# A change to a kernel

A Trainium2 kernel in raw Bass. Each change is traced through the code before it is run; then its result is given, and at the end why.

## The inputs

The reference program's inputs, by name, type and shape:

~~~text
L0_attn_x: float32 [16, 256, 128]
L0_attn_gamma: float32 [1, 1, 128]
L0_attn_beta: float32 [1, 1, 128]
L0_attn_w_qkv: float32 [128, 384]
L0_attn_w_out: float32 [128, 128]
L0_attn_b_out: float32 [128]
L0_ffn_gate_w: float32 [8, 128]
L0_ffn_w1: float32 [8, 128, 128]
L0_ffn_w2: float32 [8, 128, 128]
L0_ffn_w3: float32 [8, 128, 128]
L0_ffn_sw1: float32 [128, 128]
L0_ffn_sw2: float32 [128, 128]
L0_ffn_sw3: float32 [128, 128]
L0_ffn_expert_bias: float32 [8]
L1_attn_Wq: float32 [128, 1024]
L1_attn_Wk: float32 [128, 1024]
L1_attn_Wv: float32 [128, 1024]
L1_attn_Wo: float32 [1024, 128]
L1_attn_Kq: float32 [16, 64, 64]
L1_attn_Kk: float32 [16, 64, 64]
L1_ffn_Wqkv: float32 [6, 128, 3072]
L1_ffn_q_scale: float32 [6, 64]
L1_ffn_k_scale: float32 [6, 64]
L1_ffn_Wo: float32 [6, 1024, 128]
L1_ffn_ln_g: float32 [6, 128]
L1_ffn_ln_b: float32 [6, 128]
L1_ffn_W1: float32 [6, 128, 682]
L1_ffn_b1: float32 [6, 682]
L1_ffn_W2: float32 [6, 341, 128]
L1_ffn_b2: float32 [6, 128]
~~~

## The kernel

This version passes the check below. Parts that the changes do not touch are left out, as marked.

~~~python
from contextlib import ExitStack
import numpy as np
import concourse.bass as bass
from concourse import mybir
F32 = mybir.dt.float32
F32R = mybir.dt.float32r
BF16 = mybir.dt.bfloat16
I32 = mybir.dt.int32
ACT = mybir.ActivationFunctionType
ALU = mybir.AluOpType
AX = mybir.AxisListType
P = 128
D = 128
NBLK = 32
NSEQ = 16
SEQ = 256
H = 16
HD = 64
INNER = H * HD
PAIRS = H // 2
DEPTH = 6
WIN = 32
FH = 341
FT = [(0, 128), (128, 128), (256, 85)]
# ... lines 25 to 31 stand in the diff
def norm_stats(nc, ctx, X, tag, residual=None):
    def sb(name, shape):
        return ctx.enter_context(nc.sbuf_tensor(name + tag, shape, F32))
    mean = sb("mean", [P, NBLK])
    rstd = sb("rstd", [P, NBLK])
    with ExitStack() as inner:
        def sem(name):
            return inner.enter_context(nc.semaphore(name + tag))
        st = inner.enter_context(nc.sbuf_tensor("lst" + tag, [P, NBLK, 6], F32))
        mv = inner.enter_context(nc.sbuf_tensor("lmv" + tag, [P, NBLK, 2], F32))
        ve = inner.enter_context(nc.sbuf_tensor("lve" + tag, [P, NBLK], F32))
        half = inner.enter_context(nc.sbuf_tensor("lhalf" + tag, [P, NBLK], F32))
        half_set = sem("half_set")
        with_residual = sem("with_residual")
        stats = sem("stats")
        means = sem("means")
        kept = sem("kept")
        powered = sem("powered")
        block = inner.enter_context(nc.Block())
        parts = [slice(0, NBLK // 2), slice(NBLK // 2, NBLK)]
        @block.vector
        def _(dve):
            dve.memset(half[:], -0.5).then_inc(half_set, 1)
            if residual is not None:
                for part in parts:
                    dve.tensor_tensor(X[:, part], X[:, part], residual[:, part], ALU.add).then_inc(with_residual, 1)
            for a, part in enumerate(parts):
                if residual is not None:
                    dve.wait_ge(with_residual, a + 1)
# ... lines 61 to 68 left out
                dve.tensor_scalar(ve[:, part], mv[:, part, 1], EPS_LN, None, ALU.add).then_inc(kept, 1)
# ... lines 70 to 78 left out
def norm_stage(nc, X, tag, residual=None, keep=None):
    with ExitStack() as ctx:
        mean, rstd = norm_stats(nc, ctx, X, tag, residual)
        applied = ctx.enter_context(nc.semaphore("applied" + tag))
# ... lines 83 to 95 left out
def linear_stage(nc, X, c, w):
    with ExitStack() as ctx:
        def sb(name, shape, dt=F32):
            return ctx.enter_context(nc.sbuf_tensor(name, shape, dt))
        counters = []
        def sem(name):
            counters.append(ctx.enter_context(nc.semaphore(name)))
            return counters[-1]
        def psum(name):
            return ctx.enter_context(nc.psum_tensor(name, [P, 512], F32))
# ... lines 106 to 124 left out
        oT = sb("a_oT", [P, GS, SEQ])
# ... lines 126 to 129 left out
        loaded = ctx.enter_context(nc.semaphore("a_loaded"))
        normed = sem("a_normed")
# ... lines 132 to 150 left out
        def _(sp):
# ... lines 152 to 157 left out
            sp.dma_start(bout[:], w["b_out"].rearrange("(o d) -> o d", o=1).to_broadcast([P, D])).then_inc(loaded, 16)
# ... lines 159 to 161 left out
        def _(pe):
            pe.wait_ge(loaded, LOADED)
            with pe.Fori(0, NSEQ // GS) as g:
                for u in range(GS):
                    pe.wait_ge(normed, count(2 * GS * g + 2 * u + 2))
# ... lines 167 to 224 left out
        def _(act):
            act.wait_ge(loaded, LOADED)
            with act.Fori(0, NSEQ // GS) as g:
# ... lines 228 to 231 left out
                for u in range(GS):
# ... lines 233 to 235 left out
                    act.activation(q[:, u], K[u % 2][:, SEQ:2 * SEQ], ACT.Copy).then_inc(q_drained, 1)
                for u in range(GS):
                    act.wait_ge(turn_full, count(2 * GS * g + GS + u + 1))
                    act.activation(ket[:, u], A[u % 2][:, 0:SEQ], ACT.Copy).then_inc(turn_drained, 1)
                for u in range(GS):
                    act.wait_ge(o_full, count(GS * g + u + 1))
                    act.activation(oT[:, u], R[u % 2][:, 0:SEQ], ACT.Copy).then_inc(o_drained, 1)
        @block.vector
        def _(dve):
            dve.wait_ge(loaded, LOADED)
            with dve.Fori(0, NSEQ // GS) as g:
                dve.wait_ge(turn_full, count(2 * GS * g))
                for u in range(2 * GS):
                    b = 2 * GS * g + u
                    dve.tensor_scalar(xn[:, u], X[:, bass.ds(b, 1), :].rearrange("p o d -> p (o d)"),
                                      mean[:, bass.ds(b, 1)], rstd[:, bass.ds(b, 1)],
                                      ALU.subtract, ALU.mult).then_inc(normed, 1)
# ... lines 253 to 269 left out
                for u in range(GS):
                    dve.wait_ge(y_full, count(GS * g + u + 1))
                    x = X[:, bass.ds(2 * GS * g + 2 * u, 2), :]
                    dve.scalar_tensor_tensor(out=x, in0=x, scalar=2.0,
                                             in1=R[u % 2][:, 0:SEQ].rearrange("p (k d) -> p k d", k=2),
                                             op0=ALU.mult, op1=ALU.add).then_inc(y_summed, 1)
                    dve.wait_ge(y_summed, count(GS * g + u + 1))
                    dve.tensor_tensor(x, x, bout[:, None, :].to_broadcast([P, 2, D]), ALU.add).then_inc(y_added, 1)
                dve.wait_ge(y_added, count(GS * g + GS))
def expert_stage(nc, X, c, w):
    NE = 8
    with ExitStack() as ctx:
        def sb(name, shape, dt=F32):
            return ctx.enter_context(nc.sbuf_tensor(name, shape, dt))
        counters = []
        def sem(name):
            counters.append(ctx.enter_context(nc.semaphore(name)))
            return counters[-1]
        def psum(name):
            return ctx.enter_context(nc.psum_tensor(name, [P, 512], F32))
# ... lines 290 to 301 left out
        first = sb("e_first", [P, NBLK])
# ... lines 303 to 315 left out
        loaded = ctx.enter_context(nc.semaphore("e_loaded"))
# ... lines 317 to 330 left out
        mixed = sem("e_mixed")
# ... lines 332 to 356 left out
        def _(pe):
# ... lines 358 to 371 left out
            with pe.Fori(0, NI) as i:
                turn_x(NI + i)
                for s in range(UN + 4):
# ... lines 375 to 389 left out
                    if s >= 4:
# ... lines 391 to 399 left out
                        pe.matmul(ob[k % 2][:, 0:P], ggT[:, r % 2], w2[:, e], start=(e == 0),
                                  stop=(e == NE)).then_inc(mixed, 1)
        @block.scalar
        def _(act):
            def take_x(i):
                act.wait_ge(x_turned, count(i + 1))
                act.activation(xT[:].rearrange("p k t -> p (k t)"), xb[:], ACT.Copy).then_inc(x_ready, 1)
# ... lines 407 to 414 left out
            with act.Fori(0, NI) as i:
                take_x(NI + i)
                act.wait_ge(coeffs, count(2 * i + 2))
                for s in range(UN + 3):
# ... lines 419 to 424 left out
                    if s >= 3:
# ... lines 426 to 428 left out
                        if r >= 2:
                            act.wait_ge(mixed, count(u - 1))
# ... lines 431 to 497 left out
def feature_stage(nc, X, c, w):
    with ExitStack() as ctx:
        def sb(name, shape, dt=F32):
            return ctx.enter_context(nc.sbuf_tensor(name, shape, dt))
        counters = []
        def sem(name):
            counters.append(ctx.enter_context(nc.semaphore(name)))
            return counters[-1]
        def psum(name, n=512):
            return ctx.enter_context(nc.psum_tensor(name, [P, n], F32))
# ... lines 508 to 520 left out
        V = sb("g_V", [P, 2, 2, H, HD + 1])
        qT = sb("g_qT", [P, 2, H, SEQ])
        kT = sb("g_kT", [P, 2, H, SEQ])
        at = sb("g_at", [P, 2, 3 * P])
        zs = sb("g_zs", [P, 2, 4])
        zr = sb("g_zr", [P, 2, 4])
        on = sb("g_on", [P, 2, H, HD])
        oT = sb("g_oT", [P, PAIRS, SEQ])
# ... lines 529 to 531 left out
        acc = [psum("g_acc0"), psum("g_acc1")]
# ... lines 533 to 540 left out
        proj_drained = sem("g_proj_drained")
# ... lines 542 to 552 left out
        mixed = sem("g_mixed")
        z_kept = sem("g_z_kept")
        z_recip = sem("g_z_recip")
        head_out = sem("g_head_out")
# ... lines 557 to 574 left out
        def _(pe):
# ... lines 576 to 598 left out
            def scores(n, par, h, first):
                N = n * H + h
                if h == 0:
                    pe.wait_ge(turn_kept, count(n * F_TURN + F_TURN))
                    pe.wait_ge(proj_drained, count(n * F_PROJ + F_PROJ))
                if not (first and h < 2):
                    pe.wait_ge(masked, count(N - 1))
# ... lines 606 to 609 left out
            def mix(n, par, h, first=False):
                N = n * H + h
                pe.wait_ge(masked, count(N + 1))
                if h % 2 == 0 and not (first and h < 4):
                    pe.wait_ge(head_out, count(n * PAIRS + h // 2 - 1))
                a, o = at[:, h % 2], (h % 2) * 130
                bank = acc[h // 2 % 2]
                pe.matmul(bank[:, o:o + 65], a[:, 0:P], V[:, par, 0, h], start=True, stop=True)
                pe.matmul(bank[:, o + 65:o + 130], a[:, P:SEQ], V[:, par, 0, h], start=True, stop=False)
                pe.matmul(bank[:, o + 65:o + 130], a[:, SEQ:SEQ + P], V[:, par, 1, h],
                          start=False, stop=True).then_inc(mixed, 1)
            def turn_out(n, q):
                pe.wait_ge(head_out, count(n * PAIRS + 2 * q + 2))
# ... lines 623 to 638 left out
            def heads(n, par, first=False, ahead=2):
                for h in range(H):
                    scores(n, par, h, first)
                    if ahead >= 1:
                        project(n + 1, h)
                    if ahead >= 2:
                        project(n + 2, h - H)
                    if ahead >= 1:
                        turn_features(n + 1, h)
                    if ahead >= 2:
                        turn_features(n + 2, h - H)
                    if h >= F_MIX_LAG:
                        mix(n, par, h - F_MIX_LAG, first)
                    elif not first:
                        mix(n - 1, 1 - par, h + H - F_MIX_LAG)
                    if h in F_OUT_TURN_STEPS:
                        turn_out(n, F_OUT_TURN_STEPS.index(h))
                    if h + H in F_OUT_TURN_STEPS and not first:
                        turn_out(n - 1, F_OUT_TURN_STEPS.index(h + H))
                    if h in F_OUT_STEPS and not first:
                        out_product(n - 1, F_OUT_STEPS.index(h))
# ... lines 660 to 689 left out
        def _(act):
# ... lines 691 to 697 left out
            def project(n, par, step, first=False):
                for slot in [i for i, at_step in enumerate(F_PROJ_STEPS) if at_step == step]:
# ... lines 700 to 711 left out
                    t.then_inc(proj_drained, 1)
# ... lines 713 to 715 left out
            def drain_out(n, q):
# ... lines 717 to 719 left out
                act.activation(oT[:, 2 * q:2 * q + 2], tur[:].rearrange("p (r t) -> p r t", t=SEQ),
                               ACT.Copy).then_inc(oT_ready, 1)
            def heads(n, par, first=False, ahead=2):
                for h in range(H):
                    if ahead >= 1:
                        project(n + 1, 1 - par, h)
                    if ahead >= 2:
                        project(n + 2, par, h - H)
                    if ahead >= 1:
                        exponentials(n + 1, h)
                    if ahead >= 2:
                        exponentials(n + 2, h - H)
                    if h in F_OUT_TURN_STEPS:
                        drain_out(n, F_OUT_TURN_STEPS.index(h))
                    if h + H in F_OUT_TURN_STEPS and not first:
                        drain_out(n - 1, F_OUT_TURN_STEPS.index(h + H))
# ... lines 736 to 753 left out
        def _(dve):
            def maxima(n, unit, first):
                j = n * 4 + unit
                k, part = divmod(unit, 2)
                dve.wait_ge(proj_drained, count(n * F_PROJ + f_slot_qkv(k, part) + 1))
# ... lines 759 to 761 left out
                dve.tensor_reduce(hi[:, part, 0], f, AX.X, ALU.max).then_inc(largest, 1)
            def minima(n, unit, first):
# ... lines 764 to 768 left out
                dve.tensor_reduce(hi[:, part, 1], f, AX.X, ALU.min).then_inc(smallest, 1)
            def sums(n, unit, first):
# ... lines 771 to 775 left out
                dve.tensor_reduce(es[:, part], ex[:, part], AX.X, ALU.add).then_inc(summed, 1)
# ... lines 777 to 793 left out
            def mask(n, h, first):
                N = n * H + h
                dve.wait_ge(scored, count(N + 1))
                if not (first and h < 2):
                    dve.wait_ge(mixed, count(N - 1))
                dve.tensor_tensor(at[:, h % 2], sco[h % 2][:, 0:3 * P], tri[:], ALU.mult).then_inc(masked, 1)
            def drain_pair(n, r, first=False):
                Q = n * PAIRS + r
                dve.wait_ge(mixed, count(n * H + 2 * r + 2))
                a = acc[r % 2][:, 0:260].rearrange("p (h k d) -> p h k d", h=2, k=2)
                z, zi = zs[:, r % 2], zr[:, r % 2]
                dve.tensor_scalar(z.rearrange("p (h k) -> p h k", h=2), a[:, :, :, HD], 1e-12, None,
                                  ALU.add).then_inc(z_kept, 1)
# ... lines 807 to 811 left out
                dve.tensor_tensor(on[:, :, 2 * r:2 * r + 2].rearrange("p k h d -> p h k d"), a[:, :, :, 0:HD],
                                  zi.rearrange("p (h k) -> p h k", h=2)[:, :, :, None].to_broadcast([P, 2, 2, HD]),
                                  ALU.mult).then_inc(head_out, 1)
            def add_attn(n):
                dve.wait_ge(projected, count(n + 1))
                x = X[:, bass.ds(2 * n, 2), :]
                dve.tensor_tensor(x, x, wop[:, 0:SEQ].rearrange("p (k d) -> p k d", k=2), ALU.add).then_inc(added, 1)
            def heads(n, par, first=False, ahead=2):
                for h in range(H):
                    if (h - F_DRAIN_LAG) % 2 == 0:
                        if h >= F_DRAIN_LAG:
                            drain_pair(n, (h - F_DRAIN_LAG) // 2, first)
                        elif not first:
                            drain_pair(n - 1, PAIRS + (h - F_DRAIN_LAG) // 2)
                    if ahead >= 1:
                        softmaxes(n + 1, h)
                    if ahead >= 2:
                        softmaxes(n + 2, h - H)
                    mask(n, h, first)
                    if ahead >= 1:
                        keep_features(n + 1, 1 - par, h)
                    if ahead >= 2:
                        keep_features(n + 2, par, h - H)
                    if h == F_ADD_STEP and not first:
                        add_attn(n - 1)
            dve.memset(V[:].rearrange("p a k h d -> p (a k h) d")[:, :, HD:HD + 1], 1.0).then_inc(ones_set, 1)
            dve.wait_ge(loaded, LOADED)
            for j in range(4):
                dve.wait_ge(folded, count(j + 1))
                part, a = divmod(j, 2)
                to = wf[:, part * INNER:(part + 1) * INNER].rearrange("p (r a f) -> p r a f", a=2, f=HD)
                dve.tensor_copy(to[:, :, a], sco[a][:].rearrange("p (r f) -> p r f", f=HD)).then_inc(fold_kept, 1)
# ... lines 844 to 902 left out
PROJ = 13
TURN = 8
NEWTON = 12
# ... lines 906 to 911 left out
STEPS = 16
# ... lines 913 to 922 left out
ROWS = 16
# ... lines 924 to 926 left out
    step = FIRST_STEP + 3 * (g - 1) + t
    return () if g == 0 else (step,) if step < STEPS - 2 else (step, step + 1)
def deep_stage(nc, X, c, w):
    with ExitStack() as ctx:
        def sb(name, shape, dt=F32):
            return ctx.enter_context(nc.sbuf_tensor(name, shape, dt))
        counters = []
        def sem(name):
            counters.append(ctx.enter_context(nc.semaphore(name)))
            return counters[-1]
# ... lines 937 to 955 left out
        raw = sb("raw", [P, 2, 2, INNER])
        spare = sb("spare", [P, 4 * INNER])
        t2 = spare[:, 0:2 * INNER].rearrange("p (a n) -> p a n", a=2)
        sq = spare[:, 2 * INNER:4 * INNER].rearrange("p (a n) -> p a n", a=2)
        wqkv = spare[:, 0:3 * INNER]
# ... lines 961 to 966 left out
        sesqui = sb("sesqui", [P, 4 * H])
        half = sb("half", [P, 4])
        V = sb("V", [P, 2, 2, INNER])
        qT = sb("qT", [P, 2, PAIRS, SEQ])
        kT = sb("kT", [P, 2, PAIRS, SEQ])
# ... lines 972 to 981 stand in the diff
            return ap if len(shape) == 1 else ap.rearrange("p (a n) -> p a n", a=shape[0])
        mask32 = within(0, 512)
        xs4 = within(0, 4, D)
        xn = within(512, 4, D)
# ... lines 986 to 997 left out
        def psum(name, banks=1):
            shape = [P, 512] if banks == 1 else [P, banks, 512]
            return ctx.enter_context(nc.psum_tensor(name, shape, F32))
        sco = psum("sco", 2)
        acc = [psum("acc0"), psum("acc1")]
# ... lines 1003 to 1006 left out
        gate_ps, up_ps, out_ps = [sco[:, 0], sco[:, 1]], [acc[0][:], acc[1][:]], aux
        trn_ps = back_ps = wop
        def gen_of(slot, single):
            return gen0 if single or slot % 2 == 0 else aux
        const_in = ctx.enter_context(nc.semaphore("const_in"))
# ... lines 1012 to 1017 stand in the diff
        w1_high = sem("w1_high")
        w1_low = sem("w1_low")
        x_high = sem("x_high")
        f_low = sem("f_low")
        tables = sem("tables")
        staged = sem("staged")
        proj_full = sem("proj_full")
        proj_drained = sem("proj_drained")
# ... lines 1026 to 1035 left out
        rotated = sem("rotated")
        scored = sem("scored")
        maxed = sem("maxed")
        lowered = sem("lowered")
        exped = sem("exped")
# ... lines 1041 to 1047 stand in the diff
        attn_added = sem("attn_added")
        f_staged = sem("f_staged")
        f_bias = sem("f_bias")
        f_t1 = sem("f_t1")
        f_shifted = sem("f_shifted")
# ... lines 1053 to 1069 left out
        def _(sp):
# ... lines 1071 to 1074 left out
            def load_attn(l):
                sp.wait_ge(rotated, count(l * NSEQ * 4))
                sp.wait_ge(const_in, 32)
                sp.dma_start(wqkv, w["Wqkv"][bass.ds(l, 1)].rearrange("o d n -> (o d) n")).then_inc(wqkv_in, 16)
                sp.wait_ge(tables, count(l))
                sp.wait_ge(const_in, 32)
                sp.dma_start(qks[:, 0], w["q_scale"][bass.ds(l, 1)].to_broadcast([P, HD])).then_inc(attn_w_in, 16)
                sp.dma_start(qks[:, 1], w["k_scale"][bass.ds(l, 1)].to_broadcast([P, HD])).then_inc(attn_w_in, 16)
                sp.wait_ge(projected, count(l * NSEQ))
                sp.wait_ge(const_in, 32)
                sp.dma_start(wo[:], w["Wo"][bass.ds(l, 1)].rearrange("o (r p) n -> p (o r) n", p=P)).then_inc(attn_w_in, 16)
            def load_ffn(l):
                sp.wait_ge(f_added, count(l * 8))
                sp.wait_ge(const_in, 32)
                sp.dma_start(w1[:], w["W1"][bass.ds(l, 1)].rearrange("o d n -> (o d) n")).then_inc(ffn_w_in, 16)
                sp.dma_start(w2[:, 0:2], w["W2"][bass.ds(l, 1), 0:256].rearrange("o (r p) n -> p (o r) n", p=P)).then_inc(ffn_w_in, 16)
                sp.dma_start(w2[0:85, 2], w["W2"][bass.ds(l, 1), 256:FH].rearrange("o p n -> (o p) n")).then_inc(ffn_w_in, 16)
                sp.dma_start(b1[:], w["b1"][bass.ds(l, 1)].rearrange("o p t -> (o p) t")).then_inc(ffn_w_in, 16)
# ... lines 1093 to 1105 stand in the diff
                pe.matmul(to, a_hi, b_lo, start=True, stop=False)
                pe.matmul(to, a_lo, b_hi, start=False, stop=False)
                return pe.matmul(to, a_hi, b_hi, start=False, stop=True)
            def project(n, step, single=False):
                if step not in PROJ_STEPS:
# ... lines 1111 to 1113 left out
                pe.wait_ge(proj_drained, count(n * PROJ + (slot if single or slot < 2 else slot - 1)))
# ... lines 1115 to 1118 left out
                else:
                    k, part, a = PROJ_ORDER[slot - 1]
                    at = part * INNER + a * 512
                    t = split_product(gen[:], xT_hi[:, k * P:(k + 1) * P], xT_lo[:, k * P:(k + 1) * P],
                                      wqkv_hi[:, at:at + 512], wqkv_lo[:, at:at + 512])
                t.then_inc(proj_full, 1)
            def turn_qk(n, step):
# ... lines 1126 to 1131 left out
                for r in range(4):
                    at = (4 * a + r) * P
                    t = pe.transpose(trn[:, r * P:(r + 1) * P], raw[:, k, part, at:at + P], c["ident"][:])
                t.then_inc(turn_full, 1)
            def scores(n, par, o, j):
                N = 2 * n + o
                if j == 0:
                    pe.wait_ge(turn_kept, count(n * TURN + TURNED_FOR[o]))
                    pe.wait_ge(lowered, count(N))
                    for hp in range(2):
                        pe.matmul(sco[:, hp], identb[:], mask[:], start=True, stop=True)
                r = 4 * o + j
                for k in range(2):
                    for g in range(4):
                        q = k * P + g * WIN
                        back = 0 if q == 0 else WIN
                        at = (2 * j + k) * HD + WIN - back
                        for hp in range(2):
                            lo = 64 * hp
                            t = pe.matmul(sco[g * WIN:g * WIN + WIN, hp, at:at + back + WIN],
                                          qT[lo:lo + 64, par, r, q:q + WIN], kT[lo:lo + 64, par, r, q - back:q + WIN],
# ... lines 1153 to 1177 stand in the diff
                    pe.wait_ge(attn_added, count(n))
                for r in range(PAIRS):
                    t = pe.matmul(wop[:, k * P:(k + 1) * P], oT[:, r, k * P:(k + 1) * P], wo[:, r],
                                  start=(r == 0), stop=(r == PAIRS - 1))
                if k == 1:
                    t.then_inc(projected, 1)
            def attend(n, par, step, first=False):
                if step in range(0, 4):
# ... lines 1186 to 1195 stand in the diff
                for h in range(STEPS):
                    if not first:
                        attend(n - 1, 1 - par, h + STEPS)
                    attend(n, par, h, first)
                    if ahead >= 1:
                        project(n + 1, h)
                    if ahead >= 2:
                        project(n + 2, h - STEPS)
                    if ahead >= 1:
                        turn_qk(n + 1, h)
            def prepare(l, step):
                n = l * NSEQ
                if step == FIRST_STEP:
                    pe.wait_ge(attn_w_in, (l + 1) * ATTN_W)
# ... lines 1210 to 1212 left out
                project(n + 1, step - STEPS, True)
# ... lines 1214 to 1242 left out
            def f_hidden(m, t):
                at, rows = FT[t]
# ... lines 1245 to 1253 left out
                split_product(gate_ps[t % 2][0:rows, :], w1_hi[:, FH + at:FH + at + rows],
                              w1_lo[:, FH + at:FH + at + rows], xnT_hi[:], xnT_lo[:]).then_inc(f_gate, 1)
# ... lines 1256 to 1275 left out
            def layer(l, last):
                attention(l)
                pe.wait_ge(attn_added, count((l + 1) * NSEQ))
                pe.wait_ge(ffn_w_in, (l + 1) * FFN_W)
                pe.wait_ge(w1_high, count(l + 1))
                pe.wait_ge(w1_low, count(l + 1))
                f_in(8 * l)
                f_return(8 * l)
                f_norm(8 * l)
                if last:
                    with pe.Fori(0, 7) as g:
                        feed(l, g, True, False)
                    feed(l, 7, False, False)
                else:
                    for g in range(8):
                        feed(l, g, g < 7, True)
            pe.wait_ge(filled, count(FILLED))
# ... lines 1293 to 1299 left out
        def _(act):
            def project(n, par, step, single=False, first=False):
# ... lines 1302 to 1305 left out
                act.wait_ge(proj_full, count(n * PROJ + slot + 1))
                if slot == 0:
                    act.activation(xT_hi[0:64, 0:SEQ], gen[0:64, 0:SEQ], ACT.Copy)
                    act.activation(xT_hi[64:128, 1:SEQ + 1], gen[64:128, 0:SEQ], ACT.Copy).then_inc(x_high, 1)
                else:
                    k, part, a = PROJ_ORDER[slot - 1]
                    cols = slice(a * 512, a * 512 + 512)
                    if part == 2:
                        act.activation(V[:, par, k, cols], gen[:], ACT.Copy).then_inc(proj_drained, 1)
                    else:
                        act.activation(raw[:, k, part, cols], gen[:], ACT.Copy)
                        if a == 0 and not (first and k == 0):
                            act.wait_ge(reduced, count(n * 4 + 2 * k + part - 1))
                        act.activation(sq[:, part, cols], gen[:], ACT.Square).then_inc(proj_drained, 1)
            def keep_turn(n, par, step):
                if step not in TURN_STEPS:
                    return
                slot = TURN_STEPS.index(step)
                k, part, a = TURN_ORDER[slot]
                act.wait_ge(turn_full, count(n * TURN + slot + 1))
                act.activation((qT, kT)[part][:, par, 4 * a:4 * a + 4, k * P:(k + 1) * P],
                               trn[:].rearrange("p (r t) -> p r t", t=P), ACT.Copy).then_inc(turn_kept, 1)
# ... lines 1328 to 1348 stand in the diff
                cols = slice(piece * INNER, (piece + 1) * INNER)
                t = act.activation(wqkv_hi[:, cols], wqkv[:, cols], ACT.Copy)
                if piece == 2:
                    t.then_inc(wqkv_high, 1)
            def split_w1(l):
                act.wait_ge(ffn_w_in, (l + 1) * FFN_W)
                act.activation(w1_hi[:], w1[:], ACT.Copy).then_inc(w1_high, 1)
            def heads(n, par, first=False, ahead=2, split=None):
                for h in range(STEPS):
                    if not first:
                        attend(n - 1, h + STEPS)
                    attend(n, h)
                    if ahead >= 1:
                        project(n + 1, 1 - par, h)
                    if ahead >= 2:
                        project(n + 2, par, h - STEPS)
                    if ahead >= 1:
                        keep_turn(n + 1, 1 - par, h)
                    if ahead == 0 and split is not None and h in SPLIT_STEPS:
                        split_wqkv(split, SPLIT_STEPS.index(h))
# ... lines 1369 to 1396 left out
            def f_gelus(m, t):
                rows = FT[t][1]
# ... lines 1399 to 1402 left out
                act.activation(gl[0:rows, t % 2], gate_ps[t % 2][0:rows, :], ACT.Gelu,
                               bias=b1[0:rows, 3 + t:4 + t]).then_inc(f_gelu, 1)
# ... lines 1405 to 1415 left out
            def layer(l, last):
                act.preload_act_table(ACT.Exp)
                attention(l, last)
                act.preload_act_table(ACT.Gelu)
                act.wait_ge(attn_added, count((l + 1) * NSEQ))
                act.wait_ge(ffn_w_in, (l + 1) * FFN_W)
                f_shift(8 * l)
                f_affine(8 * l)
                if last:
                    with act.Fori(0, 7) as g:
                        feed(l, g, True, False)
                    feed(l, 7, False, False)
                else:
                    for g in range(8):
                        feed(l, g, g < 7, True)
            act.wait_ge(filled, count(DVE_FILLS))
            act.activation(xT_hi[64:128, 0:1], zero[64:128, 0:1], ACT.Copy)
            act.activation(xT_lo[64:128, 0:1], zero[64:128, 0:1], ACT.Copy).then_inc(filled, 1)
# ... lines 1434 to 1442 left out
        def _(dve):
            def heads_of(ap):
                return ap.rearrange("p (h d) -> p h d", d=HD)
            def reduce_sq(n, k, part):
                j = 2 * k + part
                dve.wait_ge(proj_drained, count(n * PROJ + slot_qkv(k, part) + 1))
                dve.tensor_reduce(ss[:, j * H:(j + 1) * H], heads_of(sq[:, part]), AX.X, ALU.add).then_inc(reduced, 1)
# ... lines 1450 to 1455 left out
            def add_parts(n, k, part):
                j = n * 4 + 2 * k + part
                dve.wait_ge(cos_part, count(j + 1))
                dve.tensor_tensor(raw[:, k, part], raw[:, k, part], t2[:, part], ALU.add).then_inc(summed, 1)
# ... lines 1460 to 1477 left out
                if step == SEED_STEP:
                    seeds(n)
            def highest(n, o):
                N = 2 * n + o
                dve.wait_ge(scored, count(N + 1))
# ... lines 1483 to 1511 stand in the diff
                dve.tensor_tensor(x, x, wop[:, 0:SEQ].rearrange("p (k d) -> p k d", k=2),
                                  ALU.add).then_inc(attn_added, 1)
            def attend(n, step, l, s, first=False):
                if step in (4, 12):
# ... lines 1516 to 1532 stand in the diff
                    if ahead >= 2:
                        project(n + 2, h - STEPS)
            def low_x(n):
                dve.wait_ge(x_high, count(n + 1))
                dve.tensor_tensor(xT_lo[0:64, 0:SEQ], gen0[0:64, 0:SEQ], xT_hi[0:64, 0:SEQ].bitcast(F32), ALU.subtract)
                dve.tensor_tensor(xT_lo[64:128, 1:SEQ + 1], gen0[64:128, 0:SEQ],
                                  xT_hi[64:128, 1:SEQ + 1].bitcast(F32), ALU.subtract).then_inc(proj_drained, 1)
            def make_tables(l):
                dve.wait_ge(attn_w_in, (l + 1) * ATTN_W)
# ... lines 1542 to 1568 left out
            def f_stat(m):
# ... lines 1570 to 1581 left out
                dve.tensor_scalar(ve[:], mv[:, :, 1], EPS_LN, None, ALU.add).then_inc(f_ve, 1)
# ... lines 1583 to 1587 left out
            def f_gated(m, t):
                rows = FT[t][1]
# ... lines 1590 to 1594 left out
                dve.scalar_tensor_tensor(out=hT[0:rows, t], in0=up_ps[t % 2][0:rows, :],
                                         scalar=b1[0:rows, t:t + 1], in1=gl[0:rows, t % 2],
                                         op0=ALU.add, op1=ALU.mult).then_inc(f_h, 1)
            def f_add(m, g):
# ... lines 1599 to 1601 left out
                dve.tensor_tensor(x, x, out_ps[:].rearrange("p (k d) -> p k d", k=4), ALU.add).then_inc(f_added, 1)
# ... lines 1603 to 1619 left out
            def layer(l, last):
                attention(l)
                dve.wait_ge(ffn_w_in, (l + 1) * FFN_W)
                f_stat(8 * l)
                f_normal(8 * l)
                f_low_part(8 * l)
                if last:
                    with dve.Fori(0, 7) as g:
                        feed(l, g, True, False)
                    feed(l, 7, False, False)
                else:
                    for g in range(8):
                        feed(l, g, g < 7, True)
                        if g == 0:
                            make_tables(l + 1)
            dve.memset(half[:], -0.5).then_inc(filled, 1)
            dve.memset(xT4[64:128, :, 0:1], 0.0).then_inc(filled, 1)
# ... lines 1637 to 1643 stand in the diff
            make_tables(0)
            for step in range(FIRST_STEP, STEPS):
                prepare(0, step)
            if DEPTH > 1:
                with dve.Fori(0, DEPTH - 1) as l:
                    layer(l, last=False)
            layer(DEPTH - 1, last=True)
        @block.gpsimd
        def _(pool):
            def sine(n, k, part, first):
                j = n * 4 + 2 * k + part
                pool.wait_ge(proj_drained, count(n * PROJ + slot_qkv(k, part) + 1))
# ... lines 1656 to 1659 left out
                for a in range(2):
                    pool.tensor_tensor(dst[:, :, a], src[:, :, 1 - a],
                                       table[:, part, 1, k, 32 * a:32 * a + 32][:, None, :].to_broadcast([P, H, 32]),
                                       ALU.mult).then_inc(sin_part, 1)
            def inverse(n):
# ... lines 1665 to 1668 left out
                for i in range(3):
                    at = n * NEWTON + 4 * i
                    pool.wait_ge(newton, count(at + 1))
                    pool.tensor_tensor(na[:], rs[:], hx[:], ALU.mult).then_inc(newton, 1)
                    pool.wait_ge(newton, count(at + 2))
                    pool.tensor_tensor(na[:], na[:], rs[:], ALU.mult).then_inc(newton, 1)
                    pool.wait_ge(newton, count(at + 3))
                    pool.tensor_tensor(na[:], sesqui[:], na[:], ALU.subtract).then_inc(newton, 1)
                    pool.wait_ge(newton, count(at + 4))
                    pool.tensor_tensor(rs[:], rs[:], na[:], ALU.mult).then_inc(newton if i < 2 else inv_norm, 1)
            def scale(n, k, part):
# ... lines 1680 to 1683 left out
                at = (2 * k + part) * H
                pool.tensor_tensor(x, x, rs[:, at:at + H][:, :, None].to_broadcast([P, H, HD]),
                                   ALU.mult).then_inc(rotated, 1)
            def stage(l, s):
                if isinstance(s, int):
                    if s > 0:
                        pool.wait_ge(proj_full, count((l * NSEQ + s - 1) * PROJ + 1))
                    pool.tensor_tensor(xs[:], X[:, 2 * s:2 * s + 2], zero[:, None, :].to_broadcast([P, 2, D]),
                                       ALU.add).then_inc(staged, 1)
                else:
                    pool.wait_ge(proj_full, count((l * NSEQ + s - 1) * PROJ + 1))
# ... lines 1695 to 1702 left out
                for j in range(4):
                    if step == SCALE_STEPS[j]:
                        scale(n, j // 2, j % 2)
                if step == STAGE_STEP:
                    stage(l, s)
# ... lines 1708 to 1714 stand in the diff
                    normalise(n, step // 8)
            def heads(l, s, ahead=2):
                for h in range(STEPS):
                    attend(l * NSEQ + s, h)
                    if ahead >= 1:
                        project(l, s + 1, h)
                    if ahead >= 2:
                        project(l, s + 2, h - STEPS)
            def prepare(l, step, first=False):
                project(l, 0, step, first)
                project(l, 1, step - STEPS)
# ... lines 1726 to 1731 left out
            def f_stage(l, g):
# ... lines 1733 to 1735 left out
                if isinstance(g, int):
                    pool.tensor_tensor(xs4, x, zero[:, None, :].to_broadcast([P, 4, D]), ALU.add).then_inc(f_staged, 1)
# ... lines 1738 to 1741 left out
                pool.tensor_tensor(x, x, b2[:, None, :].to_broadcast([P, 4, D]), ALU.add).then_inc(f_bias, 1)
# ... lines 1743 to 1749 left out
            def layer(l, last):
                heads(l, 0)
                with pool.Fori(1, NSEQ - 2) as s:
                    heads(l, s)
                heads(l, NSEQ - 2, ahead=1)
                heads(l, NSEQ - 1, ahead=0)
                if not last:
                    low_wqkv(l + 1)
                low_w1(l)
                pool.wait_ge(attn_added, count((l + 1) * NSEQ))
                pool.wait_ge(ffn_w_in, (l + 1) * FFN_W)
                f_stage(l, 0)
                if last:
                    with pool.Fori(1, 8) as g:
                        f_stage(l, g)
                else:
                    for g in range(1, 8):
                        f_stage(l, g)
                        prepare_beside(l, g - 1)
                    prepare_beside(l, 7)
            pool.wait_ge(filled, count(FILLED))
# ... lines 1771 to 1778 left out
def network(nc, c, w, out):
    with ExitStack() as ctx:
        X = ctx.enter_context(nc.sbuf_tensor("X", [P, NBLK, D], F32))
        ident = ctx.enter_context(nc.sbuf_tensor("ident", [P, P], F32))
        x_in = ctx.enter_context(nc.semaphore("x_in"))
        x_out = ctx.enter_context(nc.semaphore("x_out"))
# ... lines 1785 to 1811 left out
def shape_constants():
# ... lines 1813 to 1817 left out
    base = (half + f(0.4 * HD)) / f(1.4 * HD)
# ... lines 1819 to 1851 left out
        for t, (at, rows) in enumerate(FT):
# ... lines 1853 to 1869 left out
~~~

## The check

Each version is built for the chip and then run in the instruction-level simulator with its race detector on. The run must end, and the outputs must be finite and agree with the reference within bounds. A version can fail by a data race, a semaphore race, a deadlock, NaN or inf, wrong values, a read of memory that it has not written, or a refusal by the build. The simulator fills memory that was never written with NaN and refuses most reads of bytes that still belong to an earlier tile.

## Change 1, to the kernel above

~~~diff
--- before.py
+++ after.py
@@ -25,7 +25,7 @@
 EPS_LN = 1e-5
 NEG = -1.0e30
 MAGIC = float(np.array([0x5EF759DF], np.uint32).view(np.float32)[0])
-DVE_FILLS = 8
+DVE_FILLS = 7
 FILLED = DVE_FILLS + 1
 def count(n):
     return n + 1
@@ -972,10 +972,11 @@
         mx = sb("mx", [P, ROWS])
         den = sb("den", [P, 2, ROWS])
         rden = sb("rden", [P, 2, ROWS])
-        prT = sb("prT", [P, 2, ROWS, P + WIN])
+        Vs = sb("Vs", [P, 2, 2, INNER])
+        E = sb("E", [P, ROWS, HD])
         room = sb("room", [P, 4096])
         oT = room[:, 0:PAIRS * SEQ].rearrange("p (r t) -> p r t", t=SEQ)
-        E = room[:, PAIRS * SEQ:4096].rearrange("p (o s j) -> p o s j", o=2, s=ROWS)
+        T = room[:, PAIRS * SEQ:4096].rearrange("p (o s j) -> p o s j", o=2, s=ROWS)
         def within(start, *shape):
             size = int(np.prod(shape))
             ap = room[:, start:start + size]
@@ -1012,6 +1013,7 @@
         wqkv_in = ctx.enter_context(nc.semaphore("wqkv_in"))
         attn_w_in = ctx.enter_context(nc.semaphore("attn_w_in"))
         ffn_w_in = ctx.enter_context(nc.semaphore("ffn_w_in"))
+        v_moved = ctx.enter_context(nc.semaphore("v_moved"))
         filled = sem("filled")
         wqkv_high = sem("wqkv_high")
         wqkv_low = sem("wqkv_low")
@@ -1041,7 +1043,8 @@
         totalled = sem("totalled")
         recips = sem("recips")
         normed = sem("normed")
-        scattered = sem("scattered")
+        flipped = sem("flipped")
+        half_mixed = sem("half_mixed")
         mixed = sem("mixed")
         head_out = sem("head_out")
         projected = sem("projected")
@@ -1093,13 +1096,23 @@
                 sp.dma_start(lng[:], w["ln_g"][bass.ds(l, 1)].rearrange("o (p i) -> (o p) i", i=1)).then_inc(ffn_w_in, 16)
                 sp.dma_start(lnb[:], w["ln_b"][bass.ds(l, 1)].rearrange("o (p i) -> (o p) i", i=1)).then_inc(ffn_w_in, 16)
                 sp.dma_start(b2[:], w["b2"][bass.ds(l, 1)].to_broadcast([P, D])).then_inc(ffn_w_in, 16)
-            load_attn(0)
-            load_ffn(0)
+            def move_v(n, par):
+                sp.wait_ge(proj_drained, count(n * PROJ + PROJ))
+                sp.dma_start(Vs[WIN:P, par], V[0:P - WIN, par]).then_inc(v_moved, 16)
+                sp.dma_start(Vs[0:WIN, par, 1], V[P - WIN:P, par, 0]).then_inc(v_moved, 16)
+            def layer(l):
+                load_attn(l)
+                move_v(l * NSEQ, 0)
+                load_ffn(l)
+                move_v(l * NSEQ + 1, 1)
+                with sp.Fori(1, NSEQ // 2) as i:
+                    move_v(l * NSEQ + 2 * i, 0)
+                    move_v(l * NSEQ + 2 * i + 1, 1)
+            layer(0)
             if DEPTH > 1:
                 with sp.Fori(1, DEPTH) as l:
-                    load_attn(l)
-                    load_ffn(l)
-        WQKV, ATTN_W, FFN_W = 16, 48, 112
+                    layer(l)
+        WQKV, ATTN_W, FFN_W, V_MOVES = 16, 48, 112, 32
         @block.tensor
         def _(pe):
             def split_product(to, a_hi, a_lo, b_hi, b_lo):
@@ -1153,25 +1166,31 @@
                                           start=False, stop=True, skip_group_check=True)
                 if j == 3:
                     t.then_inc(scored, 1)
-            def mix(n, par, o, j, first):
+            def mix(n, par, o, late, first):
                 N = 2 * n + o
-                b = j // 2
-                if j == 0:
-                    pe.wait_ge(scattered, count(N + 1))
-                if j % 2 == 0 and not (first and o == 0):
-                    pe.wait_ge(head_out, count(2 * N + b - 1))
-                base = SEQ * (j % 2)
-                for k in range(2):
-                    for hp in range(2):
-                        lo, h, s = 64 * hp, 8 * o + 2 * j + hp, 8 * hp + 2 * j + k
-                        if k == 0:
-                            t = pe.matmul(acc[b][lo:lo + 64, base:base + P + WIN], V[:, par, 0, h * HD:(h + 1) * HD],
-                                          prT[:, o, s, :], start=True, stop=True)
-                        else:
-                            t = pe.matmul(acc[b][lo:lo + 64, base + P:base + SEQ], V[:, par, 1, h * HD:(h + 1) * HD],
-                                          prT[:, o, s, 0:P], start=False, stop=True, skip_group_check=True)
-                if j % 2 == 1:
-                    t.then_inc(mixed, 1)
+                if late == 0:
+                    pe.wait_ge(flipped, count(N + 1))
+                    pe.wait_ge(v_moved, (n + 1) * V_MOVES)
+                    if not (first and o == 0):
+                        pe.wait_ge(head_out, count(2 * N))
+                else:
+                    pe.wait_ge(half_mixed, count(N + 1))
+                for j in range(4):
+                    for k in range(2):
+                        at = (4 * j + 2 * k + late) * WIN
+                        for back in range(2):
+                            for b in range(2):
+                                g = 2 * late + b
+                                if back and k == 0 and g == 0:
+                                    continue
+                                rows = slice(g * WIN, g * WIN + WIN)
+                                for hp in range(2):
+                                    lo, h, s = 64 * hp, 8 * o + 2 * j + hp, 8 * hp + 2 * j + k
+                                    t = pe.matmul(acc[b][lo:lo + 64, at:at + WIN],
+                                                  (Vs if back else V)[rows, par, k, h * HD:(h + 1) * HD],
+                                                  T[rows, o, s, WIN - WIN * back:2 * WIN - WIN * back],
+                                                  start=back == 0, stop=True, skip_group_check=True)
+                t.then_inc(mixed if late else half_mixed, 1)
             def out_product(n, k):
                 if k == 0:
                     pe.wait_ge(head_out, count(4 * n + 4))
@@ -1186,10 +1205,10 @@
                     scores(n, par, 0, step)
                 if step in range(8, 12):
                     scores(n, par, 1, step - 8)
-                if step in range(12, 16):
-                    mix(n, par, 0, step - 12, first)
-                if step in range(20, 24):
-                    mix(n, par, 1, step - 20, first)
+                if step in (12, 14):
+                    mix(n, par, 0, (step - 12) // 2, first)
+                if step in (20, 22):
+                    mix(n, par, 1, (step - 20) // 2, first)
                 if step in (25, 26):
                     out_product(n, step - 25)
             def heads(n, par, first=False, ahead=2):
@@ -1328,21 +1347,21 @@
             def exps(n, o):
                 N = 2 * n + o
                 act.wait_ge(lowered, count(N + 1))
-                e = E[:, o].rearrange("p s j -> p (s j)")
+                e = E[:].rearrange("p s j -> p (s j)")
                 act.activation(e, e, ACT.Exp).then_inc(exped, 1)
             def drain_mix(n, o, b):
-                act.wait_ge(mixed, count(4 * n + 2 * o + b + 1))
+                act.wait_ge(mixed, count(2 * n + o + 1))
                 if o == 0 and b == 0:
                     act.wait_ge(projected, count(n))
-                r = 4 * o + 2 * b
-                act.activation(oT[:, r:r + 2, :].rearrange("p r t -> p (r t)"), acc[b][:], ACT.Copy).then_inc(head_out, 1)
+                to = oT[:, 4 * o:4 * o + 4, :].rearrange("p r t -> p (r t)").rearrange("p (c b q) -> p c b q", b=2, q=WIN)
+                act.activation(to[:, :, b], acc[b][:].rearrange("p (c q) -> p c q", q=WIN), ACT.Copy).then_inc(head_out, 1)
             def attend(n, step):
                 if step in (5, 13):
                     exps(n, step // 8)
-                if step in (14, 16):
-                    drain_mix(n, 0, (step - 14) // 2)
-                if step in (22, 24):
-                    drain_mix(n, 1, (step - 22) // 2)
+                if step in (15, 16):
+                    drain_mix(n, 0, step - 15)
+                if step in (23, 24):
+                    drain_mix(n, 1, step - 23)
             def split_wqkv(l, piece):
                 if piece == 0:
                     act.wait_ge(wqkv_in, (l + 1) * WQKV)
@@ -1483,29 +1502,21 @@
                 s = sco[:].rearrange("p b (c j) -> p (b c) j", j=HD)
                 dve.tensor_reduce(mx[:], s, AX.X, ALU.max).then_inc(maxed, 1)
                 dve.wait_ge(maxed, count(N + 1))
-                dve.tensor_tensor(E[:, o], s, mx[:][:, :, None].to_broadcast([P, ROWS, HD]),
+                dve.tensor_tensor(E[:], s, mx[:][:, :, None].to_broadcast([P, ROWS, HD]),
                                   ALU.subtract).then_inc(lowered, 1)
             def totals(n, o):
                 N = 2 * n + o
                 dve.wait_ge(exped, count(N + 1))
-                dve.tensor_reduce(den[:, o], E[:, o], AX.X, ALU.add).then_inc(totalled, 1)
+                dve.tensor_reduce(den[:, o], E[:], AX.X, ALU.add).then_inc(totalled, 1)
                 dve.wait_ge(totalled, count(N + 1))
                 dve.reciprocal(rden[:, o], den[:, o]).then_inc(recips, 1)
-            def scatter(n, o, b, first):
+            def flip(n, o, first):
                 N = 2 * n + o
-                if b == 1:
-                    dve.wait_ge(normed, count(N + 1))
-                    if not first:
-                        dve.wait_ge(mixed, count(2 * N - 2))
-                    for g in range(4):
-                        q = slice(g * WIN, g * WIN + WIN)
-                        dve.transpose(prT[q, o, :, q], E[q, o, :, WIN:2 * WIN])
-                else:
-                    for g in range(1, 4):
-                        q, before = slice(g * WIN, g * WIN + WIN), slice(g * WIN - WIN, g * WIN)
-                        dve.transpose(prT[before, o, :, q], E[q, o, :, 0:WIN])
-                    dve.transpose(prT[P - WIN:P, o, 0:ROWS:2, P:P + WIN],
-                                  E[0:WIN, o, 1:ROWS:2, 0:WIN]).then_inc(scattered, 1)
+                dve.wait_ge(normed, count(N + 1))
+                if not first:
+                    dve.wait_ge(mixed, count(N - 1))
+                dve.transpose(T[:, o].rearrange("p s j -> p (s j)"),
+                              E[:].rearrange("p s j -> p (s j)")).then_inc(flipped, 1)
             def add_attn(n, l, s):
                 dve.wait_ge(projected, count(n + 1))
                 x = X[:, bass.ds(2 * s, 2), :]
@@ -1516,17 +1527,15 @@
                     highest(n, step // 8)
                 if step in (6, 14):
                     totals(n, step // 8)
-                if step in (8, 9):
-                    scatter(n, 0, 9 - step, first)
-                if step in (16, 17):
-                    scatter(n, 1, 17 - step, first)
+                if step in (9, 17):
+                    flip(n, step // 16, first)
                 if step == 27:
                     add_attn(n, l, s)
-            def heads(l, s, par, first=False, second=False, ahead=2):
+            def heads(l, s, par, first=False, ahead=2):
                 n = l * NSEQ + s
                 for h in range(STEPS):
                     if not first:
-                        attend(n - 1, h + STEPS, l, s - 1, second)
+                        attend(n - 1, h + STEPS, l, s - 1, first=False)
                     attend(n, h, l, s, first)
                     if ahead >= 1:
                         project(n + 1, h)
@@ -1637,7 +1646,6 @@
             dve.memset(zero[:], 0.0).then_inc(filled, 1)
             dve.memset(sesqui[:], 1.5).then_inc(filled, 1)
             dve.memset(magic[:], MAGIC).then_inc(filled, 1)
-            dve.memset(prT[:], 0.0).then_inc(filled, 1)
             dve.wait_ge(const_in, 32)
             dve.tensor_copy(mask[:], mask32).then_inc(filled, 1)
             dve.tensor_copy(identb[:], c["ident"][:]).then_inc(filled, 1)
@@ -1708,7 +1716,7 @@
             def normalise(n, o):
                 N = 2 * n + o
                 pool.wait_ge(recips, count(N + 1))
-                pool.tensor_tensor(E[:, o], E[:, o], rden[:, o][:, :, None].to_broadcast([P, ROWS, HD]),
+                pool.tensor_tensor(E[:], E[:], rden[:, o][:, :, None].to_broadcast([P, ROWS, HD]),
                                    ALU.mult).then_inc(normed, 1)
             def attend(n, step):
                 if step in (7, 15):
~~~

### Trace

1. Hunks in order.
- `DVE_FILLS` 8 to 7.
- `prT` goes; `Vs` [P,2,2,INNER] and a separate `E` [P,16,64] come; `T` [P,2,16,64] takes the old place of `E` in `room`.
- New semaphore `v_moved`, outside `counters`; `scattered` replaced by `flipped` and `half_mixed`.
- SP: new `move_v`, placed between and after the loads of each layer.
- PE `mix`: two calls per (n, o), with K=32 row tiles, into `acc[0]` and `acc[1]`.
- PE `attend`: mix at steps 12, 14, 20, 22.
- ACT: `exps` on the single `E`; `drain_mix` reads one interleaved bank, at steps 15, 16, 23, 24.
- DVE: `E` single, `scatter` becomes `flip` at steps 9 and 17; `second` is dropped from `heads`.
- The memset of `prT` goes; Pool `normalise` uses the single `E`.

2. Fills and space. The DVE increments of `filled` are now half, xT4, zero, sesqui, magic, mask, identb: seven, which matches. `prT` held 2·16·160·4 = 20480 bytes per partition. `Vs` holds 2·2·1024·4 = 16384 and `E` 16·64·4 = 4096, together 20480. The space is unchanged.

3. Does `flip` give what `mix` reads? `T[:, o]` and `E` are both [128, 1024], and the DVE transposes 32×32 blocks. For query block g, `E[.., 0:32]` is the previous key block and `32:64` the own one. After the flip, keys lie on rows g·32.. and queries along the columns. `T[rows, o, s, WIN - WIN*back : ...]` gives 32:64 for back=0 and 0:32 for back=1, as needed.

4. Is `Vs` the matching shift? `Vs[32:128, par]` = `V[0:96, par]`, and `Vs[0:32, par, 1]` = `V[96:128, par, 0]`. `Vs[0:32, par, 0]` is never written, and its only reader would be back=1, k=0, g=0, skipped by `continue`. No unwritten read arises. Both DMAs keep partitions in dim 0.

5. PSUM bits. At one `at`, back=0 has start=True and back=1 has start=False on the same columns and quadrants, with no other start in that bank × quadrant between them. For k=0, late=0, b=0 only the start matmul exists. A later start clears bits but no data, so finished columns survive.

6. Row tiles. For late=0, `acc[0]` is written from rows 0–31 and `acc[1]` from rows 32–63; for late=1 from rows 64–95 and 96–127. The Trainium skill's PSUM page says that different row tiles must not write one bank at once. `pe.wait_ge(half_mixed, count(N + 1))` separates the halves, and its increment sits on the last matmul, MATMULs completing in order. Except where `first and o == 0`, the next group's late=0 waits for `head_out` count(2N), which follows `mixed`.

7. Output layout. `at` block c = 4j+2k+late and bank b hold t = k·128 + (2·late+b)·32. In `oT` that is c·64 + b·32, the `(c b q)` view. `drain_mix` waits for `mixed` 2n+o+1 and gives two `head_out` per group, so `out_product`'s 4n+4 still fits.

8. Single `E`. DVE order is highest(n,0) at 4, flip(n,0) at 9, highest(n,1) at 12, flip(n,1) at 17, which is step 1 of the next heads, then highest(n+1,0) at 4. `flip` waits for `normed`, after which Pool is done with `E`. `highest` writes `E` only behind its own `maxed` wait, issued after the flip on the same queue. Closed. `T[:, o]` is reused after `mixed` N-1, covering group N-2, its last reader.

9. SP order. `move_v(l*NSEQ)` needs the prepared projections only, and these need attention weights, loaded before. `load_ffn(l)` follows without a cycle. `move_v` for sequence 15 is released in heads(14), before `load_attn(l+1)` is needed. No deadlock is visible.

10. The removed `second`: the callers of the DVE `heads` are in lines left out, so whether one still passes it cannot be read.

11. `v_moved` itself: can increments of sequence n+1 meet the wait for sequence n? PE waits `(n + 1) * V_MOVES`; both DMAs of every sequence increment this one semaphore. SP waits only for `proj_drained` n·13+13 before issuing, never for `v_moved`. So move_v(n+1) is issued without completion of move_v(n), unless its release lies behind the PE wait.

12. Where is that release? PE's wait for `v_moved` of n is at heads(n) step 12. The printed helper gives prepare steps `FIRST_STEP + 3 * (g - 1) + t`, doubled at 14 to reach 15. With g up to 7 and t up to 2 the last step is FIRST_STEP+20 = 14, so FIRST_STEP is -6. The values of `PROJ_STEPS` are left out, but slot 0 of a sequence belongs at or near -6.

13. In heads(n), step 10, PE runs `project(n + 2, -6)`. Slot 0 waits `proj_drained` count((n+2)·13), which is every drain of sequence n+1. Those matmuls must stand earlier on the PE queue, or PE would block itself. Hence the last slot of n+1 is at step 10 or before (11 if slot 0 is at -5). PE then reaches step 12 with SP's condition for move_v(n+1), `proj_drained` (n+1)·13+13, already met.

14. Numbers for n=0. PE waits `v_moved` >= 32 at step 12 of heads(0). move_v(0) brings 32 and move_v(1) another 32, and move_v(1) may already be in flight. Its early engine increments can fill in for late ones of move_v(0), such as 30 + 2. The same holds for n=1 against 64, and in the loop. The skill's DMA page describes this case: two DMAs in flight on one semaphore let a wait pass before the earlier data has landed, and DMAs are not ordered by queue. In practice move_v(0) is issued long before, so values may well be right.

15. Does another edge order them? Only PE waits on `v_moved`. ACT's writes of V for n+1 go to the other parity and need nothing from move_v(n). SP's `load_ffn(0)` between moves 0 and 1 waits `f_added` and `const_in`, not `v_moved`. No edge found. The existing weight semaphores differ: their next loads wait for signs of consumption.

16. Weighing. The layout, accumulation, row tiles and the reuse of `E` and `T` close. The shared `v_moved` with two parities in flight is open on the printed lines, resting on an inferred FIRST_STEP. A leftover `second` argument would fail earlier but cannot be seen. The forecast is a semaphore race at PE's wait on `v_moved`, which increments of the following sequence's move can meet.

Verdict before the run: it fails with a semaphore race (chance of passing: 30 in 100).

### Result

The version failed with a semaphore race.

~~~text
SemaphoreRace: PE (I-6778) waits for semaphore $195 v_moved >= 32, which can be met by SP (I-6232) (incremented it to 16), SP (I-6233) (incremented it to 32) and also by SP (I-6244) (incremented it to 48), SP (I-6245) (incremented it to 64): on hardware the wait may pass after either.
~~~

## Trying a fix

Step 14 found this fault: PE I-6778 waits for `v_moved >= 32`; SP I-6232 and I-6233 are the DMAs of `move_v(0)`, I-6244 and I-6245 those of `move_v(1)`. SP must see one move complete before issuing the next; a wait ending `move_v` covers every pair of neighbours.

~~~diff
--- before.py
+++ after.py
@@ -1101,4 +1101,5 @@
                 sp.dma_start(Vs[WIN:P, par], V[0:P - WIN, par]).then_inc(v_moved, 16)
                 sp.dma_start(Vs[0:WIN, par, 1], V[P - WIN:P, par, 0]).then_inc(v_moved, 16)
+                sp.wait_ge(v_moved, (n + 1) * 32)
             def layer(l):
                 load_attn(l)
~~~

Each move adds 2·16 = 32, so the new wait is met exactly by moves 0 to n. Every increment of move n+1 then follows the increments that PE's wait counts. SP waits only for DMAs it has already issued, so no cycle arises, and space is unchanged. Reuse of `Vs` by the same parity looks ordered through `proj_drained`, though that rests on left-out steps. A race hidden by the first message is the main risk. Chance of passing: 85 in 100.

The patched version stopped with an error in the simulator.

~~~text
RuntimeError: Attempt to update semaphore #107 applied_n3 but uncleared and last updated by powered_in
~~~

### A second try, on top of the first

The first fault is gone; the new message names another stage and no longer `v_moved`. `applied_n3`, which `norm_stage` makes, was given number 107, still uncleared after `powered_in` from a stage with the tag `_in`. Such reuse likely means that the supply of fresh numbers ran out. Recounted, change 1 adds three semaphores, `v_moved`, `flipped` and `half_mixed`, and drops only `scattered`: a net increase of two. The first patch added none. The kernel before the change passed with two fewer, so the repair has to give back two. `half_mixed` can join `mixed`, since PE raises both in turn: 2N+1 after the first half, 2N+2 after the second. `maxed` can join `totalled`: only DVE raises and awaits them in the printed lines, in the order `highest`, `totals`, giving 2N+1 and 2N+2.

~~~diff
--- before.py
+++ after.py
@@ -1038,5 +1038,4 @@
         rotated = sem("rotated")
         scored = sem("scored")
-        maxed = sem("maxed")
         lowered = sem("lowered")
         exped = sem("exped")
@@ -1045,5 +1044,4 @@
         normed = sem("normed")
         flipped = sem("flipped")
-        half_mixed = sem("half_mixed")
         mixed = sem("mixed")
         head_out = sem("head_out")
@@ -1176,5 +1174,5 @@
                         pe.wait_ge(head_out, count(2 * N))
                 else:
-                    pe.wait_ge(half_mixed, count(N + 1))
+                    pe.wait_ge(mixed, count(2 * N + 1))
                 for j in range(4):
                     for k in range(2):
@@ -1192,5 +1190,5 @@
                                                   T[rows, o, s, WIN - WIN * back:2 * WIN - WIN * back],
                                                   start=back == 0, stop=True, skip_group_check=True)
-                t.then_inc(mixed if late else half_mixed, 1)
+                t.then_inc(mixed, 1)
             def out_product(n, k):
                 if k == 0:
@@ -1352,5 +1350,5 @@
                 act.activation(e, e, ACT.Exp).then_inc(exped, 1)
             def drain_mix(n, o, b):
-                act.wait_ge(mixed, count(2 * n + o + 1))
+                act.wait_ge(mixed, count(4 * n + 2 * o + 2))
                 if o == 0 and b == 0:
                     act.wait_ge(projected, count(n))
@@ -1502,6 +1500,6 @@
                 dve.wait_ge(scored, count(N + 1))
                 s = sco[:].rearrange("p b (c j) -> p (b c) j", j=HD)
-                dve.tensor_reduce(mx[:], s, AX.X, ALU.max).then_inc(maxed, 1)
-                dve.wait_ge(maxed, count(N + 1))
+                dve.tensor_reduce(mx[:], s, AX.X, ALU.max).then_inc(totalled, 1)
+                dve.wait_ge(totalled, count(2 * N + 1))
                 dve.tensor_tensor(E[:], s, mx[:][:, :, None].to_broadcast([P, ROWS, HD]),
                                   ALU.subtract).then_inc(lowered, 1)
@@ -1510,5 +1508,5 @@
                 dve.wait_ge(exped, count(N + 1))
                 dve.tensor_reduce(den[:, o], E[:], AX.X, ALU.add).then_inc(totalled, 1)
-                dve.wait_ge(totalled, count(N + 1))
+                dve.wait_ge(totalled, count(2 * N + 2))
                 dve.reciprocal(rden[:, o], den[:, o]).then_inc(recips, 1)
             def flip(n, o, first):
@@ -1516,5 +1514,5 @@
                 dve.wait_ge(normed, count(N + 1))
                 if not first:
-                    dve.wait_ge(mixed, count(N - 1))
+                    dve.wait_ge(mixed, count(2 * N - 2))
                 dve.transpose(T[:, o].rearrange("p s j -> p (s j)"),
                               E[:].rearrange("p s j -> p (s j)")).then_inc(flipped, 1)
~~~

The semaphore total returns to that of the passing kernel. ACT waits for 4n+2o+2 = 2N+2, both halves of its group; `flip` waits for 2N-2, the groups up to N-2. DVE runs `highest` at steps 4 and 12 and `totals` at 6 and 14, so they alternate strictly. No space changes. The remaining risks are a left-out line that uses a removed name, and a race or wrong value that the earlier stops hid. Chance of passing: 86 in 100.

The patched version passed the check.

The run confirms both patches together; neither semaphore merge was tested alone, and the patched version was not run on a chip. It cures the race, but moves no longer overlap and SP's later loads wait too. The first try's "must" is too strong: a semaphore per parity could also serve. So is "has to give back two": one might do, and `with_residual = sem("with_residual")` is taken even without a residual. That numbers ran out is inferred.

## Why change 1 failed

The first fault rests on a rule of the Trainium skill's DMA page: early engine increments of a later DMA can fill the count meant for an earlier one on the same semaphore, and DMAs are not ordered by their queue. Before the change no V was moved by DMA; PE read `V` and `prT` behind compute semaphores. On a chip PE could have read `Vs` before the earlier rows had landed, giving wrong sums.

The second fault is most likely one of supply. The Trainium skill's overview gives a NeuronCore 256 semaphores. A number handed out again with a count left by its former owner must first be cleared, because that count could meet a new wait too early. The simulator refuses the first update of such a number. The kernel before the change likely stayed within what was free, with little to spare; the allocator itself is not printed. This was not run on a chip.

The trace in hindsight. The forecast of a semaphore race was right, and steps 11, 13 and 14 decided it. Step 12 took FIRST_STEP as -6 by inference; the message agrees with the consequence but does not confirm the value. Step 10's doubt is settled, since every build got through and no patch touched the callers of `heads`. Step 9's finding of no deadlock is borne out for the patched version, where SP also waits for its own moves. What the trace missed is the semaphore total: step 1 listed the new ones and step 2 recounted fills and bytes, but no step asked whether later stages would still find unused numbers. The race stopped the first run before that could show.

To carry over. When a change adds a DMA that is issued again in each iteration, check whether the issuing queue can start the next iteration's DMA before this one's has landed; if it can and both raise one semaphore, the consumer's wait does not tell them apart. Count the semaphores a change adds as well as its bytes, over the whole kernel.
